# A change to a kernel

A Trainium2 kernel in raw Bass. Each change is traced through the code before it is run; then its result is given, and at the end why.

## The inputs

From the reference program:

~~~python
kernel_name = 'mk_adaln_d1_jaxref_r8_e0be88'
~~~

The reference program's inputs, by name, type and shape:

~~~text
L0_attn_x: float32 [2, 2048, 128]
L0_attn_W_in: float32 [128, 512]
L0_attn_conv_w: float32 [256, 1, 4]
L0_attn_conv_b: float32 [256]
L0_attn_W_xp: float32 [256, 40]
L0_attn_W_dt: float32 [8, 256]
L0_attn_dt_bias: float32 [256]
L0_attn_A_log: float32 [256, 16]
L0_attn_D_skip: float32 [256]
L0_attn_W_out: float32 [256, 128]
L0_ffn_Wq: float32 [128, 128]
L0_ffn_routers: float32 [255, 128]
L0_ffn_leaf_keys: float32 [256, 128]
L0_ffn_leaf_values: float32 [256, 128]
L0_ffn_Wout_w: float32 [128, 128]
L0_ffn_Wout_b: float32 [128]
L0_c: float32 [2, 128]
L0_wmod: float32 [128, 768]
~~~

## The kernel

This version passes the check below. Parts that the changes do not touch are left out, as marked.

~~~python
import math
import concourse.bass as bass
from concourse import mybir
from contextlib import ExitStack
def kernel_body(
    nc: bass.Bass,
    x: bass.AP,
    W_in: bass.AP,
    conv_w: bass.AP,
    conv_b: bass.AP,
    W_xp: bass.AP,
    W_dt: bass.AP,
    dt_bias: bass.AP,
    A_log: bass.AP,
    D_skip: bass.AP,
    W_out: bass.AP,
    Wq: bass.AP,
    routers: bass.AP,
    leaf_values: bass.AP,
    Wo: bass.AP,
    Wo_b: bass.AP,
    c: bass.AP,
    wmod: bass.AP,
    out: bass.AP,
):
    f32 = mybir.dt.float32
    bf16 = mybir.dt.bfloat16
    ALU = mybir.AluOpType
    ACT = mybir.ActivationFunctionType
    P = 128
    BATCH, L, DM = x.shape
    DI = W_out.shape[0]
    HALVES = DI // P
    R = W_dt.shape[0]
    N = (W_xp.shape[1] - R) // 2
    TAPS = conv_w.shape[2]
    HALO = TAPS - 1
    T = 512
    TILES = T // P
    CHUNKS = L // T
    GROUPS = BATCH * CHUNKS
    STEPS = N * HALVES
    K = GROUPS * STEPS
    NODES = routers.shape[0]
    LEAVES = leaf_values.shape[0]
    DEPTH = LEAVES.bit_length() - 1
    EPS = 1e-5
    THETA = 2.0 ** -5
    KNEE = -math.log(THETA)
    GATE_MIN = 0.25
    QUARTERS = 4
    NQ = N // QUARTERS
    B_HI, C_ROW, B_MID, B_LO = 0, N, 64, 96
    RB, RY, RD, RH = 3, HALVES, 5, 4
    RM = {"f": 2, "t": 1}
    AHEAD_EXP, AHEAD_FILL, AHEAD_DBU, LAG_SUM = 4, 2, 1, 3
    N_STATS, N_XHAT = 5, 7
    F_SILU, F_ABS, F_SP, F_POLY, F_DELTA, F_DU = 11, (15, 17), (18, 19, 20, 21, 22, 23), (22, 23, 24, 25), 26, (27, 28)
    F_HI, F_R1, F_MID, F_R2, F_LO = 24, 25, 26, 27, 28
    T_GATE, T_ADD, T_STATS, T_RSTD, T_XHAT = (2, 3), 15, 16, 17, 19
    U_TANH, U_SIG, U_LEAF, U_FIN = F_SILU, (13, 14), (15, 16, 17, 18, 19, 20), 31
    JOBS = {
        "f": {("z", 0): (1, (0,)), ("z", 1): (1, (1,)), ("xp", 0): (1, (2, 3, 4, 5)), ("xp", 1): (1, (6, 7, 8, 9)),
              ("dt", 0): (1, (13, 14)), ("dt", 1): (1, (15, 16)), ("xd", 0): (1, (17, 18)), ("tr", 0): (2, (28,))},
        "t": {("node", 0): (-2, (1,)), ("node", 1): (-2, (4,)), ("yt", 0): (-1, (7,)), ("yt", 1): (-1, (10,)),
              ("out", 0): (-1, (12, 13)), ("tr", 0): (-1, (21,)), ("pt", 0): (-2, (23,)), ("pt", 1): (-2, (25,)),
              ("ff", 0): (-2, (27, 28, 29))},
    }
    BY_DVE = {"out", "ff"}
    FIRST, LAST = -2, GROUPS + 1
# ... lines 71 to 80 left out
    with ctx:
        def sb(name, shape, dt=f32):
            return ctx.enter_context(nc.sbuf_tensor(name, shape, dt))
        def sem(name):
            return ctx.enter_context(nc.semaphore(name))
        ident = sb("ident", [P, P])
        sel = sb("sel", [P, N, P], bf16)
# ... lines 88 to 91 left out
        neg_knee_col = sb("neg_knee_col", [P, 1])
        knee_ln = sb("knee_ln", [P, 1])
        w_in = sb("w_in", [P, 2 * DI])
        w_xp = sb("w_xp", [P, HALVES, P])
        w_dt = sb("w_dt", [R, DI])
        dtb = sb("dtb", [P, HALVES])
        w_dtin = sb("w_dtin", [P, HALVES, R])
        w_dtin_t = sb("w_dtin_t", [R, DI])
        w_xdt = sb("w_xdt", [P, HALVES, DI])
        w_out = sb("w_out", [P, HALVES, DM])
        wq = sb("wq", [P, DM])
        rout = sb("rout", [P, 2, DM])
        leafv = sb("leafv", [P, 2, DM])
        wo = sb("wo", [P, DM])
        wo_b = sb("wo_b", [1, DM])
        taps = sb("taps", [P, DI, TAPS])
        w_conv = sb("w_conv", [P, TAPS, DI])
        zeros = sb("zeros", [P, HALO])
        cbias = sb("cbias", [P, HALVES])
        dskip = sb("dskip", [P, HALVES])
        alog = sb("alog", [P, HALVES, N])
        a_neg = sb("a_neg", [P, HALVES, N])
        c_col = sb("c_col", [P, BATCH])
        c_silu = sb("c_silu", [P, BATCH])
        c_wide = sb("c_wide", [P, BATCH, P])
        w_mod = sb("w_mod", [P, 6, DM])
        mod_col = sb("mod_col", [P, 6, BATCH])
        gate_raw = sb("gate_raw", [P, BATCH, 2, DM])
        rout_t = sb("rout_t", [P, 2 * P])
        leafv_t = sb("leafv_t", [P, 2 * P])
        wo_t = sb("wo_t", [P, DM])
        w_node = sb("w_node", [P, 2 * P])
        leaf_out = sb("leaf_out", [P, 2, DM])
        w_out_g = sb("w_out_g", [P, BATCH, HALVES, DM])
        leaf_out_g = sb("leaf_out_g", [P, BATCH, 2, DM])
        wo_b_g = sb("wo_b_g", [1, BATCH, DM])
        diag_d = sb("diag_d", [P, HALVES, P])
        xs = sb("xs", [P, GROUPS * TILES, DM])
        dA = sb("dA", [P, RD, T])
        h = sb("h", [P, RH, T])
        hc = sb("hc", [P, RH, T])
        state = sb("state", [P, STEPS])
        c_rows = sb("c_rows", [P, QUARTERS, NQ, T])
        zu = sb("zu", [P, 2, 2 * HALVES, T])
        delta = sb("delta", [P, 2, HALVES, T])
        du = sb("du", [P, 2, HALVES, T])
        b_parts = sb("b_parts", [P, 2, T], bf16)
        f_bn = sb("f_bn", [P, TILES, 6])
# ... lines 140 to 144 left out
        xd = sb("xd", [P, T])
# ... lines 146 to 150 left out
        yg = sb("yg", [P, HALVES, T])
        ygT = sb("ygT", [P, HALVES, T])
# ... lines 153 to 156 left out
        t_xhat = sb("t_xhat", [P, TILES, DM])
        t_hT = sb("t_hT", [P, T])
        go_r = sb("go_r", [P, TILES, LEAVES])
        go_l = sb("go_l", [P, TILES, LEAVES])
        prob = [sb("prob_even", [P, TILES, LEAVES // 2]), sb("prob_odd", [P, TILES, LEAVES])]
        probT = sb("probT", [P, 2, T])
        gate_sgn = prob[1][:, 0:BATCH, :].rearrange("p b (i d) -> p b i d", i=2)
        gate_abs = prob[1][:, BATCH:2 * BATCH, :].rearrange("p b (i d) -> p b i d", i=2)
        bb = [ctx.enter_context(nc.psum_tensor(f"bb{i}", [P, T], f32)) for i in range(RB)]
        yb = [ctx.enter_context(nc.psum_tensor(f"yb{i}", [P, T], f32)) for i in range(RY)]
        mb = {side: [ctx.enter_context(nc.psum_tensor(f"m{side}{i}", [P, T], f32)) for i in range(RM[side])]
              for side in RM}
        c_dram = nc.dram_tensor("c_dram", [GROUPS, N, T], f32, kind="Internal").ap()
# ... lines 170 to 178 left out
        s_pre_pe = sem("pre_products")
# ... lines 180 to 185 left out
        s_fill = sem("b_filled")
        s_dbu = sem("dbu_done")
        s_dA = sem("dA_done")
        s_scan = sem("scan_done")
        s_save = sem("state_saved")
        s_hc = sem("hc_done")
        s_sum = sem("sum_done")
# ... lines 193 to 216 left out
        s_du = sem("du_ready")
# ... lines 218 to 228 left out
        def job(side, name, part, g):
            n = job_at[side, name, part, g]
            return n, mb[side][n % RM[side]]
        def read_step(side, name, part):
            return JOBS[side][name, part][1][-1] + 1
        def wait_job(eng, side, name, part, g):
            eng.wait_ge(s_job[side], job_at[side, name, part, g] + 1)
        def wait_read(eng, side, name, part, g):
            _, by, count = read_at[side][job_at[side, name, part, g]]
            eng.wait_ge(s_read[side, by], count)
        def wait_bank(eng, side, n):
            if n >= RM[side]:
                _, by, count = read_at[side][n - RM[side]]
                eng.wait_ge(s_read[side, by], count)
        def saves(k):
            g, s = divmod(k, STEPS)
            per_batch = (CHUNKS - 1) * STEPS
            return (g // CHUNKS) * per_batch + (g % CHUNKS) * STEPS + (s if g % CHUNKS < CHUNKS - 1 else 0)
        n_front, n_rest = 12, 9
        @block.sync
        def _(sp):
            count = {s_wfront: 0, s_w: 0}
            def load(dst, src, which=s_w):
                count[which] += 1
                sp.dma_start(dst, src, allow_slow_non_contiguous=True).then_inc(which, 16)
            def load_x(g):
                b, ch = divmod(g, CHUNKS)
                sp.dma_start(xs[:, g * TILES:(g + 1) * TILES, :],
                             x[b, ch * T:(ch + 1) * T, :].rearrange("(i p) d -> p i d", p=P)).then_inc(s_x if g else s_x0, 16)
            load_x(0)
            load(c_col[:, :], c.rearrange("b k -> k b"), s_wfront)
            load(w_mod[:, :, :], wmod.rearrange("k (j d) -> k j d", j=6), s_wfront)
            load(w_in[:, :], W_in, s_wfront)
            load(taps[:, :, :].rearrange("p e k -> p (e k)"),
                 conv_w.rearrange("e o k -> (e o k)").partition_broadcast(P), s_wfront)
            load(cbias[:, :], conv_b.rearrange("(h p) -> p h", p=P), s_wfront)
            sp.wait_ge(s_wz, 1)
            xp_v = W_xp.rearrange("(h p) j -> p h j", p=P)
            for row, first, width in ((B_HI, R, N), (C_ROW, R + N, N), (B_MID, R, N), (B_LO, R, N)):
                load(w_xp[:, :, row:row + width], xp_v[:, :, first:first + width], s_wfront)
            load(w_dt[:, :], W_dt, s_wfront)
            load(dtb[:, :], dt_bias.rearrange("(h p) -> p h", p=P), s_wfront)
            load(w_dtin[:, :, :], xp_v[:, :, 0:R], s_wfront)
            load(alog[:, :, :], A_log.rearrange("(h p) n -> p h n", p=P))
            load(dskip[:, :], D_skip.rearrange("(h p) -> p h", p=P))
            load(w_out[:, :, :], W_out.rearrange("(h p) d -> p h d", p=P))
            load(wq[:, :], Wq)
            load(leafv[:, :, :], leaf_values.rearrange("(h p) d -> p h d", p=P))
            load(wo[:, :], Wo)
            load(wo_b[:, :], Wo_b.rearrange("(a n) -> a n", a=1))
            sp.wait_ge(s_rt, 1)
            load(rout[:, 0, :], routers[0:P, :])
            load(rout[0:NODES - P, 1, :], routers[P:NODES, :])
            assert (count[s_wfront], count[s_w]) == (n_front, n_rest)
            for g in range(1, GROUPS):
                load_x(g)
            for g in range(-1, LAST + 1):
                f, u = g + 1, g - 2
                if f < GROUPS:
                    wait_read(sp, "f", "xd", 0, f)
                    sp.dma_start(c_dram[f, :, :], xd[C_ROW:C_ROW + N, :]).then_inc(s_cst, 16)
                    sp.wait_ge(s_cst, 16 * (f + 1))
                    for q in range(QUARTERS):
                        if g >= 0:
                            sp.wait_ge(s_hc, g * STEPS + (q + 1) * NQ * HALVES)
                        src = c_dram[f, q * NQ:(q + 1) * NQ, :].rearrange("n t -> (n t)")
                        sp.dma_start(c_rows[:, q, :, :].rearrange("p n t -> p (n t)"),
                                     src.partition_broadcast(P)).then_inc(s_cld[q], 16)
                if u >= 0:
                    b, ch = divmod(u, CHUNKS)
                    wait_read(sp, "t", "ff", 0, u)
                    sp.dma_start(out[b, ch * T:(ch + 1) * T, :].rearrange("(i p) d -> p i d", p=P),
                                 xs[:, u * TILES:(u + 1) * TILES, :]).then_inc(s_out, 16)
            sp.wait_ge(s_out, 16 * GROUPS)
        @block.gpsimd
        def _(pool):
            seq = 0
            def chain(ins):
                nonlocal seq
                seq += 1
                ins.then_inc(s_pool, 1)
                pool.wait_ge(s_pool, seq)
            nc.gpsimd.memset(w_xp[:, :, :], 0.0).then_inc(s_wz, 1)
            nc.gpsimd.memset(rout[:, 1, :], 0.0).then_inc(s_rt, 1)
            chain(nc.gpsimd.memset(ident[:, :], 0.0))
            chain(nc.gpsimd.affine_select(out=ident[:, :], in_=ident[:, :], compare_op=ALU.not_equal, fill=1.0,
# ... lines 315 to 319 left out
            chain(nc.gpsimd.memset(ones[:, :], 1.0))
            nc.gpsimd.memset(zeros[:, :], 0.0).then_inc(s_const, 1)
            chain(nc.gpsimd.memset(sel[:, :, :], 0.0))
            for first in (B_HI, B_MID, B_LO):
                chain(nc.gpsimd.affine_select(out=sel[:, :, :], in_=sel[:, :, :], compare_op=ALU.not_equal,
                                              fill=1.0, base=-first, pattern=[[-1, N], [0, P]],
                                              channel_multiplier=1))
            nc.gpsimd.memset(half_col[:, :], 0.5).then_inc(s_const, 1)
            def leaf_products(level, side):
                n = 1 << level
                dst = prob[level % 2][:, :, 0:2 * n].rearrange("p i (n two) -> p i n two", two=2)[:, :, :, side]
                node = (go_l, go_r)[side][:, :, n - 1:2 * n - 1]
                if level == 0:
                    return nc.gpsimd.tensor_copy(dst, node)
                return nc.gpsimd.tensor_tensor(dst, prob[(level + 1) % 2][:, :, 0:n], node, ALU.mult)
            for g in range(-1, LAST + 1):
                f, u = g + 1, g - 2
                front, leaf = f < GROUPS, 0 <= u < GROUPS
                for s in range(STEPS):
                    if 0 <= g < GROUPS:
                        k, n = g * STEPS + s, s // HALVES
                        q = n // NQ
                        if s % (NQ * HALVES) == 0:
                            pool.wait_ge(s_cld[q], 16 * (g + 1))
                        pool.wait_ge(s_scan, k + 1)
                        if k >= RH:
                            pool.wait_ge(s_sum, k - RH + 1)
                        nc.gpsimd.tensor_tensor(hc[:, k % RH, :], h[:, k % RH, :], c_rows[:, q, n % NQ, :],
                                                ALU.mult).then_inc(s_hc, 1)
                    if front and s == F_R1:
                        pool.wait_ge(s_hi, f + 1)
                        nc.gpsimd.tensor_tensor(b_rest[:, :], xd[:, :], b_parts[:, f % 2, :],
                                                ALU.subtract).then_inc(s_r1, 1)
                    if front and s == F_R2:
                        pool.wait_ge(s_r1, f + 1)
                        pool.wait_ge(s_mid, f + 1)
                        nc.gpsimd.tensor_tensor(b_rest[:, :], b_rest[:, :], b_parts[:, f % 2, :],
                                                ALU.subtract).then_inc(s_r2, 1)
                    if front and s in F_DU:
                        half = F_DU.index(s)
                        pool.wait_ge(s_delta, HALVES * f + half + 1)
                        pool.wait_ge(s_silu, f + 1)
                        nc.gpsimd.tensor_tensor(du[:, f % 2, half, :], delta[:, f % 2, half, :],
                                                zu[:, f % 2, HALVES + half, :], ALU.mult).then_inc(s_du, 1)
                    if leaf and s in U_LEAF:
                        at = U_LEAF.index(s)
                        if at == 0:
                            pool.wait_ge(s_sig, u + 1)
                            for level in range(DEPTH - 4):
                                chain(leaf_products(level, 0))
# ... lines 370 to 373 left out
                        elif at == 4:
                            if u:
                                wait_job(pool, "t", "pt", 1, u - 1)
                            leaf_products(DEPTH - 1, 0).then_inc(s_leafL, 1)
                        else:
                            leaf_products(DEPTH - 1, 1).then_inc(s_prob, 1)
        @block.scalar
        def _(act):
            seq = 0
            def chain(ins):
                nonlocal seq
                seq += 1
                ins.then_inc(s_aseq, 1)
                act.wait_ge(s_aseq, seq)
            def rstd(var, out_, done, done_sem):
                act.wait_ge(var, done)
                chain(nc.scalar.activation(out_[0][:, :], out_[1][:, :], ACT.Ln))
                nc.scalar.activation(out_[0][:, :], out_[0][:, :], ACT.Exp, scale=-0.5).then_inc(done_sem, 1)
# ... lines 392 to 418 left out
            for g in range(FIRST, LAST + 1):
# ... lines 420 to 422 left out
                for s in range(STEPS):
                    k = g * STEPS + s
                    ke = k + AHEAD_EXP
                    if 0 <= ke < K:
# ... lines 427 to 430 left out
                        if ke >= RD:
                            act.wait_ge(s_scan, ke - RD + 1)
                        if ke == 0:
                            act.wait_ge(s_aneg, 1)
                        nc.scalar.activation(dA[:, ke % RD, :], delta[:, ge % 2, half, :], ACT.Exp,
                                             scale=a_neg[:, half, n:n + 1]).then_inc(s_dA, 1)
                    if norm and s == N_STATS:
                        rstd(s_fvar, (f_rs, f_ve), m2 + 1, s_frs)
                    if norm and s == read_step("f", "tr", 0):
                        fb2 = m2 // CHUNKS
                        if m2:
                            wait_job(act, "f", "xp", 1, m2 - 1)
                        if m2 % CHUNKS:
                            nc.scalar.activation(f_hT[:, 0:HALO], f_hT[:, T:T + HALO], ACT.Copy).then_inc(s_halo, 1)
                        else:
                            nc.scalar.activation(f_hT[:, 0:HALO], zeros[:, :], ACT.Copy).then_inc(s_halo, 1)
                        wait_job(act, "f", "tr", 0, m2)
                        if m2 == 0:
                            act.wait_ge(s_modc, 1)
                        act.wait_ge(s_halo, m2 + 1)
                        nc.scalar.activation(f_hT[:, HALO:HALO + T], job("f", "tr", 0, m2)[1][:, :], ACT.Identity,
                                             scale=mod_col[:, 1, fb2:fb2 + 1],
                                             bias=mod_col[:, 0, fb2:fb2 + 1]).then_inc(s_read["f", "act"], 1)
                    for half in range(HALVES):
                        if front and s == read_step("f", "xp", half):
                            wait_job(act, "f", "xp", half, f)
                            nc.scalar.activation(zu[:, f % 2, HALVES + half, :], job("f", "xp", half, f)[1][:, :],
                                                 ACT.Identity,
                                                 bias=cbias[:, half:half + 1]).then_inc(s_read["f", "act"], 1)
                        if front and s == read_step("f", "z", half):
                            wait_job(act, "f", "z", half, f)
                            if f >= 2:
                                act.wait_ge(s_gate, HALVES * (f - 2) + half + 1)
                            nc.scalar.activation(zu[:, f % 2, half, :], job("f", "z", half, f)[1][:, :],
                                                 ACT.Copy).then_inc(s_read["f", "act"], 1)
                    if front and s == F_SILU:
                        wait_read(act, "f", "xp", 1, f)
                        nc.scalar.activation(zu[:, f % 2, :, :], zu[:, f % 2, :, :], ACT.Silu).then_inc(s_silu, 1)
                    if leaf and s == U_TANH:
                        wait_read(act, "t", "node", 1, u)
                        nc.scalar.activation(go_r[:, :, :], go_r[:, :, :], ACT.Tanh, scale=0.5).then_inc(s_tanh, 1)
                    if s == F_SILU and (front or leaf):
                        nc.scalar.preload_act_table_set("natural_log_exp_and_others")
# ... lines 474 to 480 left out
                    if front and s == read_step("f", "xd", 0):
                        wait_job(act, "f", "xd", 0, f)
                        if f:
                            act.wait_ge(s_cst, 16 * f)
# ... lines 485 to 487 left out
                    if front and s == F_HI:
                        nc.scalar.activation(b_parts[:, f % 2, :], xd[:, :], ACT.Copy).then_inc(s_hi, 1)
                    if front and s == F_MID:
                        act.wait_ge(s_r1, f + 1)
# ... lines 492 to 497 left out
                    if front and s in F_ABS:
                        half = F_ABS.index(s)
                        wait_job(act, "f", "dt", half, f)
                        bank = job("f", "dt", half, f)[1]
                        if f:
# ... lines 503 to 542 left out
        def _(pe):
            def transpose(dst, src):
                return nc.tensor.transpose(dst, src, ident[:, :])
            pe.wait_ge(s_wfront, 16 * n_front)
            pe.wait_ge(s_const, 1)
            pe.wait_ge(s_csilu, 1)
            for m in range(6):
                last = nc.tensor.matmul(yb[0][:, m * BATCH:(m + 1) * BATCH], w_mod[:, m, :], c_silu[:, :],
                                        start=True, stop=True)
            last.then_inc(s_pre_pe, 1)
            pe.wait_ge(s_cwide, 1)
            for b in range(BATCH):
                for i, m in enumerate((2, 5)):
                    last = nc.tensor.matmul(yb[1][:, (2 * b + i) * DM:(2 * b + i + 1) * DM], c_wide[:, b, :],
                                            w_mod[:, m, :], start=True, stop=True)
            last.then_inc(s_pre_pe, 1)
            for hh in range(HALVES):
                last = nc.tensor.transpose(bb[0][0:R, hh * P:(hh + 1) * P], w_dtin[:, hh, :], ident[:, :])
            last.then_inc(s_wdtt, 1)
            pe.wait_ge(s_wdtc, 1)
            for hh in range(HALVES):
                last = nc.tensor.matmul(bb[1][:, hh * DI:(hh + 1) * DI], w_dtin_t[:, hh * P:(hh + 1) * P],
                                        w_dt[:, :], start=True, stop=True)
            last.then_inc(s_wdtp, 1)
            def weight_transposes():
                pe.wait_ge(s_w, 16 * n_rest)
                pe.wait_ge(s_wdt, 1)
                for i in range(2):
                    transpose(bb[0][:, i * P:(i + 1) * P], rout[:, i, :])
                    transpose(bb[1][:, i * P:(i + 1) * P], leafv[:, i, :])
                transpose(bb[2][:, 0:P], wo[:, :]).then_inc(s_pre_pe, 1)
            def weight_products():
                pe.wait_ge(s_pre_cp, 1)
                nc.tensor.matmul(mb["t"][0][:, 0:2 * P], wq[:, :], rout_t[:, :], start=True, stop=True)
                for i in range(2):
                    last = nc.tensor.matmul(mb["t"][0][:, (2 + i) * DM:(3 + i) * DM],
                                            leafv_t[:, i * P:(i + 1) * P], wo_t[:, :], start=True, stop=True)
                last.then_inc(s_pre_pe, 1)
            def product(g, side, name, part, piece, pieces):
                n, bank = job(side, name, part, g)
                b = g // CHUNKS
                if piece == 0:
                    wait_bank(pe, side, n)
                tiles = range(piece * TILES // pieces, (piece + 1) * TILES // pieces)
                if (side, name) == ("f", "tr"):
                    pe.wait_ge(s_fxh, g + 1)
                    for i in tiles:
                        last = transpose(bank[:, i * P:(i + 1) * P], f_xhat[:, i, :])
                elif name == "xp":
                    if piece == 0:
                        wait_read(pe, "f", "tr", 0, g)
                        if g == 0:
                            pe.wait_ge(s_wconv, 1)
                    last = nc.tensor.matmul(bank[:, :], w_conv[:, piece, part * P:(part + 1) * P],
                                            f_hT[:, piece:piece + T], start=piece == 0, stop=piece == TAPS - 1)
                elif name == "z":
                    wait_read(pe, "f", "tr", 0, g)
                    for i in tiles:
                        last = nc.tensor.matmul(bank[:, i * P:(i + 1) * P],
                                                f_hT[:, HALO + i * P:HALO + (i + 1) * P],
                                                w_in[:, DI + part * P:DI + (part + 1) * P], start=True, stop=True)
                elif name == "xd":
                    if piece == 0:
                        pe.wait_ge(s_silu, g + 1)
                    last = nc.tensor.matmul(bank[:, :], w_xp[:, piece, :], zu[:, g % 2, HALVES + piece, :],
                                            start=piece == 0, stop=piece == HALVES - 1)
                elif name == "dt":
                    if piece == 0:
                        pe.wait_ge(s_silu, g + 1)
                        if g == 0:
                            pe.wait_ge(s_wdt, 1)
# ... lines 614 to 620 left out
                elif name == "out":
                    if piece == 0:
                        wait_read(pe, "t", "yt", 1, g)
                        if g == 0:
                            pe.wait_ge(s_wready, 1)
                    for i in tiles:
                        for hh in range(HALVES):
                            last = nc.tensor.matmul(bank[:, i * P:(i + 1) * P], ygT[:, hh, i * P:(i + 1) * P],
                                                    w_out_g[:, b, hh, :], start=hh == 0, stop=hh == HALVES - 1)
                elif (side, name) == ("t", "tr"):
                    pe.wait_ge(s_txh, g + 1)
                    for i in tiles:
                        last = transpose(bank[:, i * P:(i + 1) * P], t_xhat[:, i, :])
                elif name == "node":
                    wait_read(pe, "t", "tr", 0, g)
                    for i in range(2):
                        tile = 2 * part + i
# ... lines 638 to 640 left out
                elif name == "pt":
                    pe.wait_ge(s_prob, g + 1)
                    pe.wait_ge(s_leafL, g + 1)
                    for i in tiles:
                        last = transpose(bank[:, i * P:(i + 1) * P],
                                         prob[(DEPTH - 1) % 2][:, i, part * P:(part + 1) * P])
                else:
                    if piece == 0:
                        wait_read(pe, "t", "pt", 1, g)
                    for i in tiles:
                        dst = bank[:, i * P:(i + 1) * P]
# ... lines 652 to 655 left out
                if piece == pieces - 1:
                    last.then_inc(s_job[side], 1)
            for g in range(FIRST, LAST + 1):
                for s in range(STEPS):
                    k = g * STEPS + s
                    kf, ks = k + AHEAD_FILL, k - LAG_SUM
                    if 0 <= kf < K:
                        gf, sf = divmod(kf, STEPS)
                        if sf == 0:
                            pe.wait_ge(s_lo, gf + 1)
                        if kf == 0:
                            pe.wait_ge(s_pre_cp, 1)
                        if kf >= RB:
                            pe.wait_ge(s_scan, kf - RB + 1)
                        nc.tensor.matmul(bb[kf % RB][:, :], sel[:, sf // HALVES, :], b_parts[:, gf % 2, :],
                                         start=True, stop=True).then_inc(s_fill, 1)
                    if 0 <= ks < K:
                        gs, ss = divmod(ks, STEPS)
                        n, half = divmod(ss, HALVES)
                        hg = HALVES * gs + half
                        bank = yb[hg % RY]
                        tiles = [slice(i * P, (i + 1) * P) for i in range(TILES)]
                        if n == 0:
                            if hg >= RY:
                                pe.wait_ge(s_gate, hg - RY + 1)
                            for tile in tiles:
                                nc.tensor.matmul(bank[:, tile], zu[:, gs % 2, HALVES + half, tile],
                                                 diag_d[:, half, :], start=tile.start == 0, stop=False,
                                                 skip_group_check=True)
                        pe.wait_ge(s_hc, ks + 1)
                        for tile in tiles:
                            last = nc.tensor.matmul(bank[:, tile], hc[:, ks % RH, tile], ident[:, :],
                                                    start=False, stop=n == N - 1, is_transpose=True,
                                                    skip_group_check=True)
                        last.then_inc(s_sum, 1)
                    for side in JOBS:
                        for (name, part), (off, steps) in JOBS[side].items():
                            if s in steps and 0 <= g + off < GROUPS:
# ... lines 694 to 699 left out
        def _(dve):
            seq = 0
            def chain(ins):
                nonlocal seq
                seq += 1
                ins.then_inc(s_dseq, 1)
                dve.wait_ge(s_dseq, seq)
            v = nc.vector
            def stats(g, bn, mv, ve, ready):
                for i in range(TILES):
                    last = v.bn_stats(bn[:, i, :], xs[:, g * TILES + i, :])
                chain(last)
                for i in range(TILES):
                    last = v.bn_aggr(mv[:, i, :], bn[:, i, :])
                chain(last)
                v.tensor_scalar(ve[:, :], mv[:, :, 1], EPS, None, ALU.add).then_inc(ready, 1)
            def normalise(g, mv, rs, rs_ready, xhat, ready):
                dve.wait_ge(rs_ready, g + 1)
                for i in range(TILES):
                    last = v.tensor_scalar(xhat[:, i, :], xs[:, g * TILES + i, :], mv[:, i, 0:1], rs[:, i:i + 1],
                                           ALU.subtract, ALU.mult)
                last.then_inc(ready, 1)
# ... lines 722 to 740 left out
            def gates():
                dve.wait_ge(s_pre_pe, 2)
                chain(v.tensor_copy(gate_raw[:, :, :, :],
                                    yb[1][:, :].rearrange("p (b i d) -> p b i d", b=BATCH, i=2)))
                v.tensor_scalar(gate_sgn[:, :, :, :], gate_raw[:, :, :, :], 0.0, 2.0, ALU.is_ge, ALU.mult)
                chain(v.scalar_tensor_tensor(gate_abs[:, :, :, :], gate_raw[:, :, :, :], -1.0,
                                             gate_raw[:, :, :, :], ALU.mult, ALU.max))
                chain(v.tensor_scalar(gate_abs[:, :, :, :], gate_abs[:, :, :, :], GATE_MIN, None, ALU.max))
                chain(v.scalar_tensor_tensor(gate_raw[:, :, :, :], gate_sgn[:, :, :, :], -1.0,
                                             gate_abs[:, :, :, :], ALU.add, ALU.mult))
            def scan_weights():
                dve.wait_ge(s_w, 16 * n_rest)
                for hh in range(HALVES):
                    v.tensor_scalar(diag_d[:, hh, :], ident[:, :], dskip[:, hh:hh + 1], None, ALU.mult)
                dve.wait_ge(s_aexp, 1)
                v.tensor_scalar(a_neg[:, :, :], a_neg[:, :, :], -1.0, None, ALU.mult).then_inc(s_aneg, 1)
                dve.wait_ge(s_pre_pe, 3)
                v.tensor_copy(rout_t[:, :], bb[0][:, 0:2 * P])
                v.tensor_copy(wo_t[:, :], bb[2][:, 0:P])
                v.tensor_copy(leafv_t[:, :], bb[1][:, 0:2 * P]).then_inc(s_pre_cp, 1)
            def tail_weights():
                dve.wait_ge(s_pre_pe, 4)
                v.tensor_copy(w_node[:, :], mb["t"][0][:, 0:2 * P])
                chain(v.tensor_copy(leaf_out[:, :, :],
                                    mb["t"][0][:, 2 * DM:4 * DM].rearrange("p (i d) -> p i d", d=DM)))
                for b in range(BATCH):
                    for i in range(2):
                        v.tensor_tensor(w_out_g[:, b, i, :], w_out[:, i, :], gate_raw[:, b, 0, :], ALU.mult)
                        v.tensor_tensor(leaf_out_g[:, b, i, :], leaf_out[:, i, :], gate_raw[:, b, 1, :], ALU.mult)
                    last = v.tensor_tensor(wo_b_g[0:1, b, :], wo_b[0:1, :], gate_raw[0:1, b, 1, :], ALU.mult)
                last.then_inc(s_wready, 1)
            for g in range(FIRST, LAST + 1):
                m2, f, t, u = g + 2, g + 1, g - 1, g - 2
                norm, front, tail, leaf = m2 < GROUPS, 0 <= f < GROUPS, 0 <= t < GROUPS, 0 <= u < GROUPS
                for s in range(STEPS):
# ... lines 776 to 778 left out
                        gates()
                    if g == -1 and s == 20:
                        scan_weights()
                    if g == -1 and s == 29:
                        tail_weights()
                    k = g * STEPS + s
                    kd = k + AHEAD_DBU
                    if 0 <= kd < K:
                        gd, sd = divmod(kd, STEPS)
                        half = sd % HALVES
                        if sd < HALVES:
                            dve.wait_ge(s_du, HALVES * gd + half + 1)
                        dve.wait_ge(s_fill, kd + 1)
                        v.tensor_tensor(bb[kd % RB][:, :], du[:, gd % 2, half, :], bb[kd % RB][:, :],
                                        ALU.mult).then_inc(s_dbu, 1)
                    if 0 <= k < K:
                        dve.wait_ge(s_dA, k + 1)
                        dve.wait_ge(s_dbu, k + 1)
                        if k >= RH:
                            dve.wait_ge(s_hc, k - RH + 1)
                        if g % CHUNKS:
                            dve.wait_ge(s_save, saves(k - STEPS + 1))
                        start = state[:, s:s + 1] if g % CHUNKS else 0.0
                        v.tensor_tensor_scan(h[:, k % RH, :], dA[:, k % RD, :], bb[k % RB][:, :], start,
                                             ALU.mult, ALU.add).then_inc(s_scan, 1)
                        if (k - 1) // STEPS % CHUNKS < CHUNKS - 1 and k:
                            dve.wait_ge(s_scan, k)
                            v.tensor_copy(state[:, (k - 1) % STEPS:(k - 1) % STEPS + 1],
                                          h[:, (k - 1) % RH, T - 1:T]).then_inc(s_save, 1)
                    if norm and s == N_STATS:
                        if m2 == 0:
                            dve.wait_ge(s_x0, 16)
                        else:
                            dve.wait_ge(s_x, 16 * (GROUPS - 1))
                        stats(m2, f_bn, f_mv, f_ve, s_fvar)
                    if norm and s == N_XHAT:
                        if m2:
                            wait_job(dve, "f", "tr", 0, m2 - 1)
                        normalise(m2, f_mv, f_rs, s_frs, f_xhat, s_fxh)
                    if front and s in F_POLY:
# ... lines 819 to 834 left out
                    if front and s == F_DELTA:
                        dve.wait_ge(s_dseq, poly_seq)
                        for half in range(HALVES):
                            v.tensor_tensor(delta[:, f % 2, half, :], delta[:, f % 2, half, :], sp_ln[:, half, :],
                                            ALU.add).then_inc(s_delta, 1)
                    if tail and s in T_GATE:
                        half = T_GATE.index(s)
                        hg = HALVES * t + half
                        dve.wait_ge(s_sum, t * STEPS + STEPS - HALVES + half + 1)
                        if t:
                            wait_job(dve, "t", "yt", half, t - 1)
# ... lines 846 to 864 left out
_INS = ["L0_attn_x", "L0_attn_W_in", "L0_attn_conv_w", "L0_attn_conv_b", "L0_attn_W_xp", "L0_attn_W_dt",
        "L0_attn_dt_bias", "L0_attn_A_log", "L0_attn_D_skip", "L0_attn_W_out", "L0_ffn_Wq", "L0_ffn_routers",
        "L0_ffn_leaf_values", "L0_ffn_Wout_w", "L0_ffn_Wout_b", "L0_c", "L0_wmod"]
_OUTS = [((2, 2048, 128), "float32")]
def kernel(**inputs):
# ... lines 870 to 875 left out
    for name in _INS:
        a = _np.ascontiguousarray(inputs[name])
        arrays[f"in_{name}_dram"] = a
        args.append(nc.dram_tensor(f"in_{name}_dram", a.shape, _mybir.dt.from_np(a.dtype), kind="ExternalInput").ap())
    for i, (shape, dtype) in enumerate(_OUTS):
        dt = _mybir.dt.from_np(_np.dtype(dtype))
        args.append(nc.dram_tensor(f"out_{i}_dram", shape, dt, kind="ExternalOutput").ap())
# ... lines 883 to 887 left out
~~~

## The check

Each version is built for the chip and then run in the instruction-level simulator with its race detector on. The run must end, and the outputs must be finite and agree with the reference within bounds. A version can fail by a data race, a semaphore race, a deadlock, NaN or inf, wrong values, a read of memory that it has not written, or a refusal by the build. The simulator fills memory that was never written with NaN and refuses most reads of bytes that still belong to an earlier tile.

## Change 1, to the kernel above

~~~diff
--- before.py
+++ after.py
@@ -51,13 +51,14 @@
     QUARTERS = 4
     NQ = N // QUARTERS
     B_HI, C_ROW, B_MID, B_LO = 0, N, 64, 96
-    RB, RY, RD, RH = 3, HALVES, 5, 4
+    PAIRS = K // HALVES
+    RB, RY, RD, RP, RW = 3, HALVES, 5, 4, 2
     RM = {"f": 2, "t": 1}
-    AHEAD_EXP, AHEAD_FILL, AHEAD_DBU, LAG_SUM = 4, 2, 1, 3
+    AHEAD_EXP, AHEAD_FILL, AHEAD_DBU, LAG_SUM = 4, 3, 2, 5
     N_STATS, N_XHAT = 5, 7
     F_SILU, F_ABS, F_SP, F_POLY, F_DELTA, F_DU = 11, (15, 17), (18, 19, 20, 21, 22, 23), (22, 23, 24, 25), 26, (27, 28)
     F_HI, F_R1, F_MID, F_R2, F_LO = 24, 25, 26, 27, 28
-    T_GATE, T_ADD, T_STATS, T_RSTD, T_XHAT = (2, 3), 15, 16, 17, 19
+    T_GATE, T_ADD, T_STATS, T_RSTD, T_XHAT = (4, 5), 15, 16, 17, 19
     U_TANH, U_SIG, U_LEAF, U_FIN = F_SILU, (13, 14), (15, 16, 17, 18, 19, 20), 31
     JOBS = {
         "f": {("z", 0): (1, (0,)), ("z", 1): (1, (1,)), ("xp", 0): (1, (2, 3, 4, 5)), ("xp", 1): (1, (6, 7, 8, 9)),
@@ -95,16 +96,10 @@
         w_xp = sb("w_xp", [P, HALVES, P])
         w_dt = sb("w_dt", [R, DI])
         dtb = sb("dtb", [P, HALVES])
-        w_dtin = sb("w_dtin", [P, HALVES, R])
-        w_dtin_t = sb("w_dtin_t", [R, DI])
         w_xdt = sb("w_xdt", [P, HALVES, DI])
         w_out = sb("w_out", [P, HALVES, DM])
         wq = sb("wq", [P, DM])
-        rout = sb("rout", [P, 2, DM])
-        leafv = sb("leafv", [P, 2, DM])
-        wo = sb("wo", [P, DM])
         wo_b = sb("wo_b", [1, DM])
-        taps = sb("taps", [P, DI, TAPS])
         w_conv = sb("w_conv", [P, TAPS, DI])
         zeros = sb("zeros", [P, HALO])
         cbias = sb("cbias", [P, HALVES])
@@ -114,9 +109,7 @@
         c_col = sb("c_col", [P, BATCH])
         c_silu = sb("c_silu", [P, BATCH])
         c_wide = sb("c_wide", [P, BATCH, P])
-        w_mod = sb("w_mod", [P, 6, DM])
         mod_col = sb("mod_col", [P, 6, BATCH])
-        gate_raw = sb("gate_raw", [P, BATCH, 2, DM])
         rout_t = sb("rout_t", [P, 2 * P])
         leafv_t = sb("leafv_t", [P, 2 * P])
         wo_t = sb("wo_t", [P, DM])
@@ -128,9 +121,9 @@
         diag_d = sb("diag_d", [P, HALVES, P])
         xs = sb("xs", [P, GROUPS * TILES, DM])
         dA = sb("dA", [P, RD, T])
-        h = sb("h", [P, RH, T])
-        hc = sb("hc", [P, RH, T])
-        state = sb("state", [P, STEPS])
+        dbu = sb("dbu", [P, RW, HALVES, T])
+        h = sb("h", [P, RP, HALVES, T])
+        state = sb("state", [P, N, HALVES])
         c_rows = sb("c_rows", [P, QUARTERS, NQ, T])
         zu = sb("zu", [P, 2, 2 * HALVES, T])
         delta = sb("delta", [P, 2, HALVES, T])
@@ -160,6 +153,14 @@
         go_l = sb("go_l", [P, TILES, LEAVES])
         prob = [sb("prob_even", [P, TILES, LEAVES // 2]), sb("prob_odd", [P, TILES, LEAVES])]
         probT = sb("probT", [P, 2, T])
+        taps = ygT[:, :, :].rearrange("p a (b k) -> p (a b) k", k=TAPS)
+        rout = yg[:, 0, 0:2 * DM].rearrange("p (i d) -> p i d", i=2)
+        leafv = yg[:, 0, 2 * DM:4 * DM].rearrange("p (i d) -> p i d", i=2)
+        wo = yg[:, 1, 0:DM]
+        w_dtin = yg[:, 1, DM:DM + HALVES * R].rearrange("p (h r) -> p h r", h=HALVES)
+        w_dtin_t = t_xhat[0:R, 0:HALVES, :].rearrange("r h e -> r (h e)")
+        w_mod = probT[:, :, :].rearrange("p a t -> p (a t)")[:, 0:6 * DM].rearrange("p (j d) -> p j d", j=6)
+        gate_raw = prob[0][:, :, :].rearrange("p i n -> p (i n)").rearrange("p (b i d) -> p b i d", b=BATCH, i=2)
         gate_sgn = prob[1][:, 0:BATCH, :].rearrange("p b (i d) -> p b i d", i=2)
         gate_abs = prob[1][:, BATCH:2 * BATCH, :].rearrange("p b (i d) -> p b i d", i=2)
         bb = [ctx.enter_context(nc.psum_tensor(f"bb{i}", [P, T], f32)) for i in range(RB)]
@@ -240,10 +241,11 @@
             if n >= RM[side]:
                 _, by, count = read_at[side][n - RM[side]]
                 eng.wait_ge(s_read[side, by], count)
-        def saves(k):
-            g, s = divmod(k, STEPS)
-            per_batch = (CHUNKS - 1) * STEPS
-            return (g // CHUNKS) * per_batch + (g % CHUNKS) * STEPS + (s if g % CHUNKS < CHUNKS - 1 else 0)
+        def saves(pair):
+            g, n = divmod(pair, N)
+            return (g // CHUNKS) * (CHUNKS - 1) * N + (g % CHUNKS) * N + (n if saved(pair) else 0)
+        def saved(pair):
+            return pair // N % CHUNKS < CHUNKS - 1
         n_front, n_rest = 12, 9
         @block.sync
         def _(sp):
@@ -274,7 +276,7 @@
             load(w_out[:, :, :], W_out.rearrange("(h p) d -> p h d", p=P))
             load(wq[:, :], Wq)
             load(leafv[:, :, :], leaf_values.rearrange("(h p) d -> p h d", p=P))
-            load(wo[:, :], Wo)
+            load(wo, Wo)
             load(wo_b[:, :], Wo_b.rearrange("(a n) -> a n", a=1))
             sp.wait_ge(s_rt, 1)
             load(rout[:, 0, :], routers[0:P, :])
@@ -290,7 +292,7 @@
                     sp.wait_ge(s_cst, 16 * (f + 1))
                     for q in range(QUARTERS):
                         if g >= 0:
-                            sp.wait_ge(s_hc, g * STEPS + (q + 1) * NQ * HALVES)
+                            sp.wait_ge(s_hc, g * N + (q + 1) * NQ)
                         src = c_dram[f, q * NQ:(q + 1) * NQ, :].rearrange("n t -> (n t)")
                         sp.dma_start(c_rows[:, q, :, :].rearrange("p n t -> p (n t)"),
                                      src.partition_broadcast(P)).then_inc(s_cld[q], 16)
@@ -336,15 +338,16 @@
                 f, u = g + 1, g - 2
                 front, leaf = f < GROUPS, 0 <= u < GROUPS
                 for s in range(STEPS):
-                    if 0 <= g < GROUPS:
-                        k, n = g * STEPS + s, s // HALVES
-                        q = n // NQ
-                        if s % (NQ * HALVES) == 0:
+                    if 0 <= g < GROUPS and s % HALVES == HALVES - 1:
+                        n = s // HALVES
+                        pair, q = g * N + n, n // NQ
+                        if n % NQ == 0:
                             pool.wait_ge(s_cld[q], 16 * (g + 1))
-                        pool.wait_ge(s_scan, k + 1)
-                        if k >= RH:
-                            pool.wait_ge(s_sum, k - RH + 1)
-                        nc.gpsimd.tensor_tensor(hc[:, k % RH, :], h[:, k % RH, :], c_rows[:, q, n % NQ, :],
+                        pool.wait_ge(s_scan, HALVES * (pair + 1))
+                        if saved(pair):
+                            pool.wait_ge(s_save, saves(pair) + 1)
+                        hp = h[:, pair % RP, :, :]
+                        nc.gpsimd.tensor_tensor(hp, hp, c_rows[:, q, n % NQ, :].unsqueeze(1).broadcast_to([P, HALVES, T]),
                                                 ALU.mult).then_inc(s_hc, 1)
                     if front and s == F_R1:
                         pool.wait_ge(s_hi, f + 1)
@@ -570,7 +573,7 @@
                 for i in range(2):
                     transpose(bb[0][:, i * P:(i + 1) * P], rout[:, i, :])
                     transpose(bb[1][:, i * P:(i + 1) * P], leafv[:, i, :])
-                transpose(bb[2][:, 0:P], wo[:, :]).then_inc(s_pre_pe, 1)
+                transpose(bb[2][:, 0:P], wo).then_inc(s_pre_pe, 1)
             def weight_products():
                 pe.wait_ge(s_pre_cp, 1)
                 nc.tensor.matmul(mb["t"][0][:, 0:2 * P], wq[:, :], rout_t[:, :], start=True, stop=True)
@@ -659,15 +662,16 @@
                 for s in range(STEPS):
                     k = g * STEPS + s
                     kf, ks = k + AHEAD_FILL, k - LAG_SUM
-                    if 0 <= kf < K:
-                        gf, sf = divmod(kf, STEPS)
-                        if sf == 0:
+                    if 0 <= kf < K and kf % HALVES == 0:
+                        pair = kf // HALVES
+                        gf, n = divmod(pair, N)
+                        if n == 0:
                             pe.wait_ge(s_lo, gf + 1)
-                        if kf == 0:
+                        if pair == 0:
                             pe.wait_ge(s_pre_cp, 1)
-                        if kf >= RB:
-                            pe.wait_ge(s_scan, kf - RB + 1)
-                        nc.tensor.matmul(bb[kf % RB][:, :], sel[:, sf // HALVES, :], b_parts[:, gf % 2, :],
+                        if pair >= RB:
+                            pe.wait_ge(s_dbu, pair - RB + 1)
+                        nc.tensor.matmul(bb[pair % RB][:, :], sel[:, n, :], b_parts[:, gf % 2, :],
                                          start=True, stop=True).then_inc(s_fill, 1)
                     if 0 <= ks < K:
                         gs, ss = divmod(ks, STEPS)
@@ -682,9 +686,9 @@
                                 nc.tensor.matmul(bank[:, tile], zu[:, gs % 2, HALVES + half, tile],
                                                  diag_d[:, half, :], start=tile.start == 0, stop=False,
                                                  skip_group_check=True)
-                        pe.wait_ge(s_hc, ks + 1)
+                        pe.wait_ge(s_hc, ks // HALVES + 1)
                         for tile in tiles:
-                            last = nc.tensor.matmul(bank[:, tile], hc[:, ks % RH, tile], ident[:, :],
+                            last = nc.tensor.matmul(bank[:, tile], h[:, ks // HALVES % RP, half, tile], ident[:, :],
                                                     start=False, stop=n == N - 1, is_transpose=True,
                                                     skip_group_check=True)
                         last.then_inc(s_sum, 1)
@@ -782,29 +786,35 @@
                     if g == -1 and s == 29:
                         tail_weights()
                     k = g * STEPS + s
+                    if 0 <= k < K:
+                        n, half = divmod(s, HALVES)
+                        pair = k // HALVES
+                        dve.wait_ge(s_dA, k + 1)
+                        if half == 0:
+                            dve.wait_ge(s_dbu, pair + 1)
+                            if pair >= RP:
+                                dve.wait_ge(s_sum, HALVES * (pair - RP + 1))
+                            if g % CHUNKS:
+                                dve.wait_ge(s_save, saves(pair - N) + 1)
+                        start = state[:, n, half:half + 1] if g % CHUNKS else 0.0
+                        v.tensor_tensor_scan(h[:, pair % RP, half, :], dA[:, k % RD, :], dbu[:, pair % RW, half, :],
+                                             start, ALU.mult, ALU.add).then_inc(s_scan, 1)
+                        if half == 0 and pair and saved(pair - 1):
+                            dve.wait_ge(s_scan, k)
+                            v.tensor_copy(state[:, (pair - 1) % N, :],
+                                          h[:, (pair - 1) % RP, :, T - 1]).then_inc(s_save, 1)
                     kd = k + AHEAD_DBU
-                    if 0 <= kd < K:
-                        gd, sd = divmod(kd, STEPS)
-                        half = sd % HALVES
-                        if sd < HALVES:
-                            dve.wait_ge(s_du, HALVES * gd + half + 1)
-                        dve.wait_ge(s_fill, kd + 1)
-                        v.tensor_tensor(bb[kd % RB][:, :], du[:, gd % 2, half, :], bb[kd % RB][:, :],
+                    if 0 <= kd < K and kd % HALVES == 0:
+                        pair = kd // HALVES
+                        gd, n = divmod(pair, N)
+                        if n == 0:
+                            dve.wait_ge(s_du, HALVES * (gd + 1))
+                        dve.wait_ge(s_fill, pair + 1)
+                        if pair >= RW:
+                            dve.wait_ge(s_scan, HALVES * (pair - RW + 1))
+                        v.tensor_tensor(dbu[:, pair % RW, :, :], du[:, gd % 2, :, :],
+                                        bb[pair % RB][:, :].unsqueeze(1).broadcast_to([P, HALVES, T]),
                                         ALU.mult).then_inc(s_dbu, 1)
-                    if 0 <= k < K:
-                        dve.wait_ge(s_dA, k + 1)
-                        dve.wait_ge(s_dbu, k + 1)
-                        if k >= RH:
-                            dve.wait_ge(s_hc, k - RH + 1)
-                        if g % CHUNKS:
-                            dve.wait_ge(s_save, saves(k - STEPS + 1))
-                        start = state[:, s:s + 1] if g % CHUNKS else 0.0
-                        v.tensor_tensor_scan(h[:, k % RH, :], dA[:, k % RD, :], bb[k % RB][:, :], start,
-                                             ALU.mult, ALU.add).then_inc(s_scan, 1)
-                        if (k - 1) // STEPS % CHUNKS < CHUNKS - 1 and k:
-                            dve.wait_ge(s_scan, k)
-                            v.tensor_copy(state[:, (k - 1) % STEPS:(k - 1) % STEPS + 1],
-                                          h[:, (k - 1) % RH, T - 1:T]).then_inc(s_save, 1)
                     if norm and s == N_STATS:
                         if m2 == 0:
                             dve.wait_ge(s_x0, 16)
~~~

### Trace

1. Hunks in diff order.
- Constants: adds RP=4 and RW=2, drops RH. AHEAD_FILL 2→3, AHEAD_DBU 1→2, LAG_SUM 3→5, T_GATE (2,3)→(4,5).
- Buffers: w_dtin, w_dtin_t, rout, leafv, wo, taps, w_mod and gate_raw stop being allocations and become views of yg, t_xhat, ygT, probT and prob[0]. hc is removed, dbu [P,2,2,T] is added, h becomes [P,4,2,T], and state becomes [P,N,HALVES].
- `saves`/`saved` count pairs.
- SP: the c_rows wait is on s_hc per pair. `wo` is used unindexed here and in the PE transpose.
- Pool: one in-place multiply per pair on h, with waits on s_scan and s_save.
- PE: one fill per pair into bb[pair%3], gated by s_dbu. Sums read h.
- DVE: the scan comes first, reading dbu. The state save covers a pair. The dbu product follows, one per pair, from du and a broadcast PSUM bank.
- ScalarE and JOBS are untouched.

2. Sizes. The output shape gives BATCH 2, L 2048, DM 128, so T=512, CHUNKS=4, GROUPS=8. HALVES=2 follows from the two-half layout (DI=256). With C_ROW=N and B_MID=64, N=16 fits the step tables (U_FIN=31, so STEPS=32). K=256.

3. Are the setup views legal and free? taps needs 256·4=1024 elements and ygT has 2·512. w_mod needs 768 of probT's 1024. gate_raw needs 2·2·128=512, which is prob[0]'s 4·128. rout, leafv, wo and w_dtin take separate parts of yg. The hosts are tail buffers: yg is first written by gates at g=1, and prob[0] by Pool at g=2. gate_raw is last read in tail_weights at g=-1, s=29. rout, leafv and wo are read by the PE transposes before s_pre_pe reaches 3, and DVE waits for that. The w_conv builder is left out (front_weights), so the exact last reader of taps is not visible. Nothing conflicts in the printed lines.

4. Are the operands legal? The dbu product has du in SBUF and bb in PSUM, only one PSUM tensor input, with an SBUF output. Pool's multiply touches only SBUF. Its in-place access uses the same pattern for input and output, and each core stays on its own partitions. The PE transposes write fp32 into yb as before. No refusal is seen.

5. Ring for h. The scan of pair p waits `s_sum >= 2*(p-3)`. Pair p-4 ends at ks=2p-7, count 2p-6, which is the same number, so the slot is free. The state copy of pair p-1 waits `s_scan >= k`=2p, and Pool waits `saves(pair)+1` before overwriting h. Pair 0 gives count 1, pair 15 gives 16. At g=1 pair 16 waits saves(0)+1=1. Closed.

6. Ring for dbu and bb. The dbu write of pair p waits `s_scan >= 2*(p-1)`, so pair p-2 is scanned. Fill p waits `s_dbu >= p-2`, so pair p-3 has been read out of its bank. Pair 0: fill at k=-3 (g=-1, s=29), after s_lo, which belongs to ScalarE step 28. The product is at s=30, after s_du=2 from Pool steps 27 and 28. Closed.

7. dA ring: exp ke waits `s_scan >= ke-4`. ScalarE step k issues exp k+4 before its read steps. DVE step k needs s_dA k+1, issued at ScalarE step k-4. Closed as long as ScalarE is not held more than four steps behind DVE.

8. Does the later gate disturb anything that waits on s_gate? There are two printed waiters. PE: at n==0 it waits `s_gate >= hg-RY+1`. The sum for half 0 of group gs now falls at s=5, the gate of group gs-1 at DVE s=4; half 1 is at s=6 against s=5. Those match. ScalarE: the z read has `if f >= 2: act.wait_ge(s_gate, HALVES * (f - 2) + half + 1)`. It sits at read_step z0 = 1 and z1 = 2, and did not move.

9. Take g=1: f=2, t=0. ScalarE at s=1 issues exp 37, then waits s_gate >= 1 before reading z0. Gate 0 is issued by DVE at g=1, s=4, behind `dve.wait_ge(s_sum, t * STEPS + STEPS - HALVES + half + 1)` = 31. Count 31 is the sum ks=30, issued by PE at k=30+5=35, that is g=1, s=3.

10. Can PE reach s=3 of g=1? At s=2 the JOBS table has ("xp",0) piece 0, with off 1, f=2. `product` does `if piece == 0: wait_bank(pe, side, n)`, which waits for the read of job n-2. PE issues z0 at s=0, z1 at s=1 and xp0 at s=2, and s_job counts completions in that order, so the numbers must be n-2, n-1, n. RM["f"]=2, so xp0 needs z0's bank read, the s_read["f","act"] increment on ScalarE's z0 copy. At s=2 PE has issued sums only up to ks=34-5=29, count 30.

11. The cycle: PE (g=1, s=2) waits for ScalarE's z0 read. ScalarE (s=1) waits for s_gate 1. DVE's gate (s=4) waits for s_sum 31. That sum stands behind the blocked xp0 matmul on PE's own stream. A wait at the head of an in-order stream holds everything behind it, and the PE's pull-ahead of LDWEIGHTS does not move matmuls.

12. Might s_gate get its first count elsewhere? The gate's increment line is left out, but the PE wait in units of hg and the per-half ScalarE wait both count gates, one per half. A different source would break the protection of yb. With the old numbers, ks=30 came at k=33 (s=1), before xp0 at s=2, and the gate at s=2 needed only that. So the old schedule has no cycle and the count reading agrees with the passing kernel.

13. Does something fail earlier, before g=1, s=2? At g=0, f=1, so the z read has no s_gate wait and the cycle is absent. c_rows reloads wait s_hc `g*N+(q+1)*NQ`, matching one increment per pair: 4, 8, 12, 16 at g=0. DVE at g=1, s=0 to 3 needs sums up to 2·17-6=28 (ks=27, PE k=32), which is reached. No race is found in the rings.

14. Weighing: the riskier-looking in-place h multiply is closed by the s_save and s_sum waits. The fault is the longer sum lag against the unmoved z read and xp0 bank wait. It holds on every schedule, at the second group. Forecast: the run stops with PE, ScalarE and DVE waiting on each other.

Verdict before the run: it deadlocks (chance of passing: 3 in 100).

### Result

The version deadlocked.

~~~text
DeadlockException: Deadlock detected!
simulate(): machine quiescent with 7 timeline(s) still parked — deadlock:
  Core 0: DVE waits for PE, PE waits for ACT, ACT waits for DVE.
  Core 0: DVE is stuck at I-4932 (EventSemaphore, just before kernel.py:815): b_filled (Sem116) is 19 and must be >= 20. PE I-2431 (Matmult, kernel.py:674) would add 1, but comes 2 instructions after I-2428, where PE is stuck; 108 more instructions would add to it.
  Core 0: PE is stuck at I-2428 (EventSemaphore, just before kernel.py:599): f_product_read_by_act (Sem125) is 17 and must be >= 18. ACT I-1136 (Activation, kernel.py:467) would add 1, but ACT is stuck at it; 46 more instructions would add to it.
  Core 0: ACT is stuck at I-1136 (Activation, kernel.py:467): y_gated (Sem155) is 0 and must be >= 1. DVE I-4935 (TensorTensor, kernel.py:856) would add 1, but comes 2 instructions after I-4932, where DVE is stuck; 15 more instructions would add to it.
  Core 0: SP is stuck at I-102 (DMACopy, kernel.py:291): f_product_read_by_act (Sem125) is 17 and must be >= 24. ACT I-1136 (Activation, kernel.py:467) would add 1, but ACT is stuck at it; 46 more instructions would add to it.
  Core 0: PL is stuck at I-298 (EventSemaphore, just before kernel.py:350): scan_done (Sem119) is 37 and must be >= 38. DVE I-4937 (TensorScalarPtr, kernel.py:800) would add 1, but comes 3 instructions after I-4932, where DVE is stuck; 218 more instructions would add to it.
~~~

## Trying a fix

Step 11 found this cycle: b_filled 20 parks DVE at g=1, s=4, just before the gate's s_sum wait. PE's pair-19 fill (s=3) stands behind xp0, which needs read 18, z0. Repair: start xp0 at s=3, after that step's fill and sum, keeping the lag.

~~~diff
--- before.py
+++ after.py
@@ -62,5 +62,5 @@
     U_TANH, U_SIG, U_LEAF, U_FIN = F_SILU, (13, 14), (15, 16, 17, 18, 19, 20), 31
     JOBS = {
-        "f": {("z", 0): (1, (0,)), ("z", 1): (1, (1,)), ("xp", 0): (1, (2, 3, 4, 5)), ("xp", 1): (1, (6, 7, 8, 9)),
+        "f": {("z", 0): (1, (0,)), ("z", 1): (1, (1,)), ("xp", 0): (1, (3, 4, 5, 6)), ("xp", 1): (1, (7, 8, 9, 10)),
               ("dt", 0): (1, (13, 14)), ("dt", 1): (1, (15, 16)), ("xd", 0): (1, (17, 18)), ("tr", 0): (2, (28,))},
         "t": {("node", 0): (-2, (1,)), ("node", 1): (-2, (4,)), ("yt", 0): (-1, (7,)), ("yt", 1): (-1, (10,)),
~~~

PE now issues fill 20 and sum 31 at s=3 before xp0 can block, so gate 0 runs at DVE s=4 and ScalarE reads z0. Gate 1 needs sum 32, issued at PE s=4. The second xp read moves to s=11, still ahead of the Silu in that step's code. Left-out job tables and later reuse of the setup views remain the risk; a hidden race could still show. Chance of passing: 84 in 100.

The patched version passed the check.

The pass confirms that starting xp0 at step 3 cures the cycle, with the pairing and the new leads and lag kept and no wait added; the patched version was not run on a chip. It gives up the one step between the second xp read and the Silu: both now stand in step 11. Moving xp0 without xp1 was not run, so the need to move xp1 is not proven.

## Why change 1 failed

The rule is that a wait holds everything behind it on an in-order stream; it comes from the code and the message. Before the change, the sum for gate 0 and the fill for the product ahead of that gate were both issued at PE k=33, s=1, before xp0 at s=2. The lag of 5 moved that sum to s=3, and the gate's move to s=4 put the pair-19 product, whose fill is also at s=3, in front of it. The cycle lies in the program's own semaphores, so a chip would hang as well (not run).

The trace in hindsight. The trace's forecast was right. Steps 9 to 11 decided it.

Step 11 is incomplete on DVE's link: it names only the gate's sum wait. DVE stood at an earlier wait, `s_fill >= 20`, and the sum wait would have held it after that. Step 14's "longer sum lag" therefore leaves out the fill.

Step 12 has the same gap where it says that the old gate at s=2 "needed only that" sum: this holds for the gate's own wait, but the product in front of it on DVE also waited for the fill kf=35 (count 36), issued at k=33 as well. Its conclusion that the old schedule has no such cycle stands. Step 12 also rested on the left-out gate increment. The message bears it out: `y_gated` 0, one increment by DVE and 15 more, 16 in all. Step 2's guess of N=16 fits the fills, 19+1+108 = 128 for 8 groups.

The last reader of taps in step 3 is in left-out lines; the passing run reported no race there.

To carry over. When a software pipeline's leads, lags or gate step change, replay a group in which all the waits are live. Follow each wait to its producer and on through every wait that stands in front of that producer on its own engine's stream, such as the bank wait of an unmoved job. The chain must never come back to the wait it started from.
